# A change to a kernel

A Trainium2 kernel in raw Bass. Each change is traced through the code before it is run; then its result is given, and at the end why.

## The inputs

From the reference program:

~~~python
kernel_name = 'mk_flamingo_gated_d2_seqx_r4_9d2ee8'
~~~

The reference program's inputs, by name, type and shape:

~~~text
x: float32 [4, 512, 256]
ctx_1024: float32 [4, 512, 256]
g_xattn: float32 [2]
g_ffn: float32 [2]
L0_xattn_Wq: float32 [256, 256]
L0_xattn_bq: float32 [256]
L0_xattn_Wk: float32 [256, 256]
L0_xattn_bk: float32 [256]
L0_xattn_Wv: float32 [256, 256]
L0_xattn_bv: float32 [256]
L0_xattn_rel_emb: float32 [16, 249]
L0_ffn_W1: float32 [256, 1024]
L0_ffn_b1: float32 [1024]
L0_ffn_quantum_phases: float32 [1024]
L0_ffn_quantum_weights_real: float32 [1024]
L0_ffn_quantum_weights_imag: float32 [1024]
L0_ffn_W2: float32 [1024, 256]
L0_ffn_b2: float32 [256]
L1_xattn_Wq: float32 [256, 256]
L1_xattn_bq: float32 [256]
L1_xattn_Wk: float32 [256, 256]
L1_xattn_bk: float32 [256]
L1_xattn_Wv: float32 [256, 256]
L1_xattn_bv: float32 [256]
L1_xattn_Wo: float32 [256, 256]
L1_xattn_bo: float32 [256]
L1_ffn_ln_gamma: float32 [256]
L1_ffn_ln_beta: float32 [256]
L1_ffn_mu: float32 [256, 16, 16]
L1_ffn_scale: float32 [1]
L1_ffn_w1: float32 [16, 256, 64]
L1_ffn_b1: float32 [16, 64]
L1_ffn_w2: float32 [16, 64, 256]
L1_ffn_b2: float32 [16, 256]
~~~

## The kernel

This version passes the check below. Parts that the changes do not touch are left out, as marked.

~~~python
from contextlib import ExitStack
import concourse.bass as bass
from concourse import mybir
F32 = mybir.dt.float32
F32R = mybir.dt.float32r
BF16 = mybir.dt.bfloat16
FP16 = mybir.dt.float16
ALU = mybir.AluOpType
ACT = mybir.ActivationFunctionType
AX = mybir.AxisListType
P = 128
B, S, D = 4, 512, 256
H = 16
DH = D // H
TOK = B * S
NT = TOK // P
QT = S // P
KC = D // P
F = 1024
FT = F // P
E_, SL, HID = 16, 16, 64
ES = E_ * SL
# ... lines 23 to 60 left out
            def _(pool):
                for sem in self.sems:
                    pool.sem_clear(sem)
# ... lines 64 to 66 left out
    def sb(self, name, shape, dt=F32):
        return self.ctx.enter_context(self.nc.sbuf_tensor(name, shape, dt))
# ... lines 69 to 80 left out
    chain, sin_in, sin_out, tanh_done = s("ld_chain"), s("ld_sinin"), s("ld_sinout"), s("ld_tanh")
# ... lines 82 to 84 left out
        def sb(name, shape, dt=F32):
            return local.enter_context(nc.sbuf_tensor(name, shape, dt))
# ... lines 87 to 89 left out
        turned = [local.enter_context(nc.psum_tensor(f"turned{i}", [P, 512], F32)) for i in range(4)]
# ... lines 91 to 150 left out
            def _(pool):
                pool.memset(k.ident[:, :], 0.0).then_inc(zeroed, 1)
                pool.memset(antif[:, :], 0.0).then_inc(zeroed, 1)
                pool.memset(k.ones[:, :], 1.0).then_inc(zeroed, 1)
                pool.wait_ge(zeroed, 3)
                pool.affine_select(out=k.ident[:, :], in_=k.ident[:, :], compare_op=ALU.not_equal, fill=1.0,
                                   base=0, pattern=[[-1, P]], channel_multiplier=1).then_inc(diag, 1)
                pool.affine_select(out=antif[:, :], in_=antif[:, :], compare_op=ALU.not_equal, fill=1.0,
                                   base=1 - P, pattern=[[1, P]], channel_multiplier=1).then_inc(diag, 1)
                pool.wait_ge(diag, 2)
                pool.tensor_scalar(k.anti[:, :], antif[:, :], 1.0, 0.0, ALU.mult, ALU.add).then_inc(ident_done, 1)
                pool.tensor_scalar(k.identb[:, :], k.ident[:, :], 1.0, 0.0, ALU.mult, ALU.add).then_inc(ident_done, 1)
                pool.wait_ge(ident_done, 2)
            @block.tensor
            def _(pe):
                pe.wait_ge(diag, 2)
                pe.wait_ge(loaded, LOADS)
                for n in range(4):
                    for ic in range(KC):
                        for oc in range(KC):
                            last = pe.transpose(turned[n][:, ic * D + oc * P:ic * D + oc * P + P],
                                                wraw[:, n, oc, ic * P:ic * P + P], k.ident[:, :])
                    last.then_inc(wt_ready, 1)
# ... lines 174 to 176 left out
                def then(ins):
                    step[0] += 1
                    ins.then_inc(chain, 1)
                    dve.wait_ge(chain, step[0])
# ... lines 181 to 222 left out
    stats, aggr, eps_done, sd_done, rstd_done, normed, turned, taken = map(
        s, ("stats", "aggr", "eps", "sd", "rstd", "normed", "turned", "taken"))
    AHEAD_BANKS = 2 * KC
    with ExitStack() as local:
        def sb(n, shape, dt=F32):
            return local.enter_context(nc.sbuf_tensor(f"{name}_{n}", shape, dt))
        st = sb("st", [P, NT, 6])
# ... lines 230 to 233 left out
        xn = sb("xn", [P, 2, QT, D])
        bank = [[local.enter_context(nc.psum_tensor(f"{name}_bank{e}{c}", [P, S], F32)) for c in range(KC)]
                for e in range(2)]
# ... lines 237 to 263 left out
            def _(act):
                act.sem_inc(taken, AHEAD_BANKS)
                if norm:
                    act.wait_ge(eps_done, 1)
                    act.activation(sd[:, :], var[:, :], ACT.Sqrt).then_inc(sd_done, 1)
                with act.Fori(0, B // 2) as i:
                    for e in range(2):
                        for c in range(KC):
                            act.wait_ge(turned, i * 2 * KC + e * KC + c + 1 + AHEAD_BANKS)
                            act.activation(dst[:, c, bass.ds(i * 2 * S + e * S, S)], bank[e][c][:, :],
                                           ACT.Copy).then_inc(taken, 1)
            @block.tensor
            def _(pe):
                pe.sem_inc(turned, AHEAD_BANKS)
                with pe.Fori(0, B // 2) as i:
                    for e in range(2):
                        pe.wait_ge(normed, i * 2 * QT + e * QT + QT)
                        pe.wait_ge(taken, i * 2 * KC + e * KC + KC)
                        for c in range(KC):
                            for j in range(QT):
                                last = pe.transpose(bank[e][c][:, j * P:j * P + P],
                                                    xn[:, e, j, c * P:c * P + P], k.ident[:, :])
                            last.then_inc(turned, 1)
def project_phase(k, layer):
# ... lines 288 to 290 left out
    stored = [s(f"stored{u}") for u in range(2 * KC)]
# ... lines 292 to 294 left out
    scale = (DH ** -0.5, 1.0)
    moving = (k.hT, k.ctxT)
    RING = 2 * KC
    with ExitStack() as local:
        def sb(n, shape, dt=F32):
            return local.enter_context(nc.sbuf_tensor(f"pr{layer}_{n}", shape, dt))
# ... lines 301 to 305 left out
        bank = [local.enter_context(nc.psum_tensor(f"pr{layer}_bank{i}", [P, S], F32)) for i in range(RING)]
        vbank = [local.enter_context(nc.psum_tensor(f"pr{layer}_vbank{i}", [P, D], F32)) for i in range(2)]
# ... lines 308 to 374 left out
            def _(sp):
                for u in range(RING):
                    sp.sem_inc(stored[u], 16)
                with sp.Fori(0, B) as b:
                    for u, (w, c) in enumerate(units):
                        sp.wait_ge(low_done, b * RING + u + 1 + RING)
                        sp.dma_start(k.parts[w].ap()[:, c * P:c * P + P, bass.ds(b * S, S)].rearrange("n p t -> p n t"),
                                     part[:, u, :, :]).then_inc(stored[u], 16)
                for u in range(RING):
                    sp.wait_ge(stored[u], 16 * (B + 1))
def attention_phase(k, layer):
# ... lines 386 to 395 left out
    max_made, max_taken, scores_made, exp_done = map(s, ("maxmade", "maxtaken", "scores", "exp"))
# ... lines 397 to 399 left out
    ones_done = s("ones")
# ... lines 401 to 404 left out
    with ExitStack() as local:
        def sb(n, shape, dt=F32):
            return local.enter_context(nc.sbuf_tensor(f"at{layer}_{n}", shape, dt))
# ... lines 408 to 411 left out
        mx = sb("mx", [P, 2, NT])
# ... lines 413 to 439 left out
        with nc.Block() as block:
# ... lines 441 to 471 left out
            def _(pe):
                pe.sem_inc(pv_done, RING)
                def maxima(i, d, j):
                    buf, b = d // B % STACKS, d % B
                    if b == 0 and j == 0:
                        pe.wait_ge(stack_in[buf], i * (LOADS * 16) + (d // BODY + 1) * LOADS * 16)
                    g, m = divmod(j, MG)
                    if m == 0:
                        pe.wait_ge(max_taken, i * (BODY * MGU) + d * MGU + g + 1)
                    mm = pe.matmul(mbank[g % 2][:, m, :], qs[0:KROWS, buf, b * S + j * P:b * S + j * P + P],
                                   ks[0:KROWS, buf, b * S:b * S + S], start=True, stop=True)
                    if m == MG - 1:
                        mm.then_inc(max_made, 1)
# ... lines 485 to 500 left out
                def values(i, d, kt):
# ... lines 502 to 511 left out
                    for qt in range(QT):
                        pe.matmul(obank[buf][:, qt * 64:qt * 64 + VW], hi(buf, kt, qt), k.v[:, b * QT + kt, h, :],
                                  start=kt == 0 and qt == 0, stop=False, skip_group_check=True)
                        mm = pe.matmul(obank[buf][:, qt * 64:qt * 64 + VLO], remn[:, buf, kt, qt * P:qt * P + P],
                                       k.v[:, b * QT + kt, h, 0:VLO], start=False, stop=kt == QT - 1,
                                       skip_group_check=True)
# ... lines 518 to 528 left out
                def slot(i, c, now, ahead):
# ... lines 530 to 542 left out
            def _(act):
                act.sem_inc(exp_done, 2)
                act.sem_inc(out_taken, 2)
                def exp(i, d, kt):
# ... lines 547 to 561 left out
                def slot(i, c, now, ahead):
# ... lines 563 to 571 left out
            def _(dve):
                dve.sem_inc(max_taken, 2)
                def maxima(i, d, g):
                    dve.wait_ge(max_made, i * (BODY * MGU) + d * MGU + g + 1)
                    buf, t = d // B % 2, d % B * QT + g * MG
                    if biased:
                        dve.memset(tick[:, g:g + 1], 0.0)
                        for m in range(MG):
                            end = (g * MG + m) * P + S
                            last = slab[:, d // B % STACKS, end - 1:end]
                            back = bass.AP(slab, last.offset, [list(last.ap[0]), [-1, S]])
# ... lines 583 to 589 left out
                def negate(a, i, c, buf):
# ... lines 591 to 608 left out
                def slot(i, c, now, ahead):
# ... lines 610 to 619 left out
            def _(pool):
# ... lines 621 to 631 left out
                def remainders(i, d):
                    for kt in range(QT):
                        if not on_dve(d, kt):
                            pool.wait_ge(exp_done, i * (BODY * QT) + d * QT + kt + 1 + 2)
# ... lines 636 to 640 left out
                def slot(i, c, now, ahead):
# ... lines 642 to 649 left out
def combine(k, dve, chain_sem, start, t, out, gate):
    parts = k.oraw[:, t, :, 1:VW].rearrange("p h (n d) -> p h d n", n=3)
    dve.tensor_reduce(k.osum[:, t % 2, :, :], parts, AX.X, ALU.add).then_inc(chain_sem, 1)
    dve.reciprocal(k.orec[:, t % 2, :], k.oraw[:, t, :, 0]).then_inc(chain_sem, 1)
    dve.wait_ge(chain_sem, start + 2)
    rec = k.orec[:, t % 2, :].unsqueeze(2).to_broadcast([P, H, DH])
# ... lines 656 to 658 left out
def residual0_phase(k, a):
    nc = k.nc
    chain, w_in = k.sem("r0_chain"), k.sem("r0_w")
    with nc.Block() as block:
        @block.sync
        def _(sp):
            sp.dma_start(k.w1[:, :, :], a["L0_ffn_W1"].rearrange("(c p) f -> p c f", p=P)).then_inc(w_in, 16)
            sp.dma_start(k.w2[:, :, :], a["L0_ffn_W2"].rearrange("(c p) d -> p c d", p=P)).then_inc(w_in, 16)
            sp.wait_ge(w_in, 32)
        @block.vector
        def _(dve):
            n = 0
            for t in range(NT):
                o = k.o[:, t % 2, :]
                n = combine(k, dve, chain, n, t, o, None)
                dve.wait_ge(chain, n)
                dve.scalar_tensor_tensor(out=k.x[:, t, :], in0=o, scalar=k.gate[:, 0:1], in1=k.x[:, t, :],
                                         op0=ALU.mult, op1=ALU.add)
def residual1_phase(k):
    nc = k.nc
    chain, turned, turned_out, made, added = (k.sem("r1_" + n) for n in ("chain", "turned", "turnedout", "made", "added"))
    with ExitStack() as local:
        oT = local.enter_context(nc.sbuf_tensor("r1_oT", [P, 2, KC, P], F32))
        tb = [local.enter_context(nc.psum_tensor(f"r1_tb{i}", [P, KC, P], F32)) for i in range(2)]
        yb = [local.enter_context(nc.psum_tensor(f"r1_yb{i}", [P, D], F32)) for i in range(2)]
        with nc.Block() as block:
            @block.vector
            def _(dve):
                n = 0
                for t in range(NT + 2):
                    if t < NT:
                        if t >= 2:
                            dve.wait_ge(turned, t - 1)
                        n = combine(k, dve, chain, n, t, k.o[:, t % 2, :], None)
                    if t >= 2:
                        u = t - 2
                        dve.wait_ge(made, u + 1)
                        dve.scalar_tensor_tensor(out=k.x[:, u, :], in0=yb[u % 2][:, :], scalar=k.gate[:, 1:2],
                                                 in1=k.x[:, u, :], op0=ALU.mult, op1=ALU.add).then_inc(added, 1)
            @block.gpsimd
            def _(pool):
                for t in range(NT):
                    pool.wait_ge(added, t + 1)
                    pool.tensor_tensor(k.x[:, t, :], k.x[:, t, :], k.bob[:, :], ALU.add)
            @block.scalar
            def _(act):
                for t in range(NT):
                    act.wait_ge(turned, t + 1)
                    if t >= 2:
                        act.wait_ge(made, t - 1)
                    act.activation(oT[:, t % 2], tb[t % 2][:, :, :], ACT.Copy).then_inc(turned_out, 1)
            @block.tensor
            def _(pe):
                for t in range(NT + 1):
                    if t < NT:
                        pe.wait_ge(chain, 3 * t + 3)
                        if t >= 2:
                            pe.wait_ge(turned_out, t - 1)
                        for c in range(KC):
                            last = pe.transpose(tb[t % 2][:, c, :], k.o[:, t % 2, c * P:c * P + P], k.ident[:, :])
                        last.then_inc(turned, 1)
                    if t >= 1:
                        u = t - 1
                        pe.wait_ge(turned_out, u + 1)
                        if u >= 2:
                            pe.wait_ge(added, u - 1)
                        for c in range(KC):
                            last = pe.matmul(yb[u % 2][:, :], oT[:, u % 2, c, :], k.wt1[:, 3, c, :],
                                             start=c == 0, stop=c == KC - 1)
                        last.then_inc(made, 1)
def ffn_phase(k):
    nc = k.nc
    s = lambda n: k.sem("ff_" + n)
    h_made, turns_done, whole_done, frac_done, sin_done, mixed, act_done, y_made, y_taken = map(
        s, ("hmade", "turns", "whole", "frac", "sin", "mixed", "act", "ymade", "ytaken"))
    with ExitStack() as local:
        def sb(n, shape, dt=F32):
            return local.enter_context(nc.sbuf_tensor("ff_" + n, shape, dt))
        turns, whole, frac, sine, mix, hid = (sb(n, [P, 2, S]) for n in ("turns", "whole", "frac", "sine", "mix", "hid"))
        hb = [local.enter_context(nc.psum_tensor(f"ff_hb{i}", [P, S], F32)) for i in range(4)]
        yb = [local.enter_context(nc.psum_tensor(f"ff_yb{i}", [P, D], F32)) for i in range(QT)]
        with nc.Block() as block:
            @block.tensor
            def _(pe):
                pe.sem_inc(y_made, 2)
                with pe.Fori(0, B) as b:
                    def hidden(f):
                        pe.wait_ge(mixed, b * FT + f + 1)
                        for c in range(KC):
                            last = pe.matmul(hb[f % 4][:, :], k.w1[:, c, f * P:f * P + P],
                                             k.hT[:, c, bass.ds(b * S, S)], start=c == 0, stop=c == KC - 1)
                        last.then_inc(h_made, 1)
                    def second(f):
# ... lines 752 to 754 left out
                        for j in range(QT):
                            last = pe.matmul(yb[j][:, :], hid[:, f % 2, j * P:j * P + P], k.w2[:, f, :],
                                             start=f == 0, stop=f == FT - 1, skip_group_check=True)
                        last.then_inc(y_made, 1)
# ... lines 759 to 765 left out
            def _(act):
                with act.Fori(0, B) as b:
                    def sines(f):
                        act.wait_ge(frac_done, b * FT + f + 1)
                        act.activation(sine[:, f % 2, :], frac[:, f % 2, :], ACT.Sin, scale=SIN_SCALE)\
                            .then_inc(sin_done, 1)
                    def relus(f):
                        act.wait_ge(mixed, b * FT + f + 1 + 4)
                        act.wait_ge(y_made, b * FT + f + 1)
                        act.activation(hid[:, f % 2, :], mix[:, f % 2, :], ACT.Relu, bias=k.b1c[:, f:f + 1])\
                            .then_inc(act_done, 1)
                    for f in range(FT + 2):
                        if f < FT:
                            act.wait_ge(h_made, b * FT + f + 1)
                            act.activation(turns[:, f % 2, :], hb[f % 4][:, :], ACT.Identity,
                                           bias=k.phase[:, f:f + 1], scale=0.1 / TWO_PI).then_inc(turns_done, 1)
# ... lines 782 to 786 left out
            def _(dve):
                dve.sem_inc(mixed, 4)
                dve.sem_inc(y_taken, 1)
                with dve.Fori(0, B) as b:
                    def mixes(f):
# ... lines 792 to 794 left out
                        dve.scalar_tensor_tensor(out=mix[:, f % 2, :], in0=sine[:, f % 2, :],
                                                 scalar=k.coef[:, f:f + 1], in1=hb[f % 4][:, :],
                                                 op0=ALU.mult, op1=ALU.add).then_inc(mixed, 1)
                    for f in range(FT + 1):
                        if f < FT:
                            dve.wait_ge(turns_done, b * FT + f + 1)
                            dve.tensor_scalar(whole[:, f % 2, :], turns[:, f % 2, :], ROUND, ROUND,
                                              ALU.add, ALU.subtract).then_inc(whole_done, 1)
# ... lines 803 to 808 left out
                    for j in range(QT):
                        t = bass.ds(b * QT + j, 1)
                        xt = tile_of(k.x, t)
                        ins = dve.scalar_tensor_tensor(out=xt, in0=yb[j][:, :], scalar=k.gate[:, 2:3], in1=xt,
                                                       op0=ALU.mult, op1=ALU.add)
                        ins.then_inc(y_taken, 1)
            @block.gpsimd
            def _(pool):
                with pool.Fori(0, B) as b:
                    for j in range(QT):
                        pool.wait_ge(y_taken, b * QT + j + 2)
                        t = bass.ds(b * QT + j, 1)
                        xt = tile_of(k.x, t)
                        pool.tensor_tensor(xt, xt, k.b2b[:, :], ALU.add)
# ... lines 823 to 830 stand in the diff
        def sb(n, shape, dt=F32):
            return local.enter_context(nc.sbuf_tensor("mn_" + n, shape, dt))
        st = sb("st", [P, NT, 6])
        mv = sb("mv", [P, NT, 2])
        mv2 = sb("mv2", [P, NT, 2])
        var = sb("var", [P, 2, NT])
        sd = sb("sd", [P, 2, NT])
        rstd = sb("rstd", [P, 2, NT])
        norm2 = sb("norm2", [P, NT])
        norm = sb("norm", [P, NT])
        unit = sb("unit", [P, NT])
        junk = sb("junk", [P, D])
        xu = sb("xu", [P, 2, QT, D])
        sq = sb("sq", [P, KC, ES])
        munorm = sb("munorm", [P, ES])
        murec = sb("murec", [P, ES])
        mub = local.enter_context(nc.psum_tensor("mn_mub", [P, ES], F32))
        bank = [local.enter_context(nc.psum_tensor(f"mn_bank{i}", [P, S], F32)) for i in range(2 * KC)]
        with nc.Block() as block:
            @block.vector
            def _(dve):
                n = [0]
                def then(*instructions):
                    for ins in instructions:
                        n[0] += 1
# ... lines 856 to 862 stand in the diff
                dve.tensor_tensor(sq[:, :, :], k.mu[:, :, :], k.mu[:, :, :], ALU.mult).then_inc(mu_sq, 1)
                for m, (src, mvs) in enumerate(((k.x, mv), (k.xn, mv2))):
                    if m == 1:
                        stats(k.xn, mv2)
# ... lines 867 to 878 stand in the diff
                then(*[dve.tensor_tensor(k.mu[:, c, :], k.mu[:, c, :], murec[:, :], ALU.mult) for c in range(KC)])
                dve.wait_ge(sqrt_out, 4)
                then(dve.tensor_scalar(norm[:, :], norm[:, :], NORM_EPS, None, ALU.max))
                then(dve.reciprocal(unit[:, :], norm[:, :]))
                then(dve.tensor_scalar(unit[:, :], unit[:, :], k.scale[:, 0:1], None, ALU.mult))
                for t in range(NT):
# ... lines 885 to 891 stand in the diff
                for m in range(2):
                    act.wait_ge(sqrt_in, m + 1)
                    act.activation(sd[:, m, :], var[:, m, :], ACT.Sqrt).then_inc(sqrt_out, 1)
                act.wait_ge(mu_sum, 1)
                act.activation(munorm[:, :], mub[:, :], ACT.Sqrt).then_inc(sqrt_out, 1)
                for t in range(NT):
# ... lines 898 to 904 stand in the diff
                for b in range(B):
                    for c in range(KC):
                        act.wait_ge(turned, b * KC + c + 1)
                        act.activation(k.hT[:, c, b * S:b * S + S], bank[(b % 2) * KC + c][:, :], ACT.Copy)\
                            .then_inc(taken, 1)
            @block.tensor
            def _(pe):
                pe.wait_ge(mu_sq, 1)
                for c in range(KC):
                    last = pe.matmul(mub[:, :], k.ones[:, :], sq[:, c, :], start=c == 0, stop=c == KC - 1)
                last.then_inc(mu_sum, 1)
                for b in range(B):
                    pe.wait_ge(unit_done, b * QT + QT)
                    if b >= 2:
                        pe.wait_ge(taken, (b - 1) * KC)
                    for c in range(KC):
                        for j in range(QT):
# ... lines 922 to 931 stand in the diff
                sp.dma_start(k.gamma[:, :], row(a["L1_ffn_ln_gamma"])).then_inc(w_in, 16)
                sp.dma_start(k.beta[:, :], row(a["L1_ffn_ln_beta"])).then_inc(w_in, 16)
def experts_phase(k, a, out):
    nc = k.nc
# ... lines 936 to 947 stand in the diff
        def ps(n, shape, dt=F32):
# ... lines 949 to 1136 stand in the diff
        k.x = k.sb("x", [P, NT, D])
        k.gate = k.sb("gate", [P, 4])
        k.ident = k.sb("ident", [P, P])
        k.identb = k.sb("identb", [P, P], BF16)
        k.anti = k.sb("anti", [P, P], F32R)
        k.ones = k.sb("ones", [P, P])
        k.wt1 = k.sb("wt1", [P, 4, KC, D])
        k.bqk = k.sb("bqk", [P, 2, 2, KC])
        k.bvb = k.sb("bvb", [P, 2, D])
        k.bob = k.sb("bob", [P, D])
        k.b2b = k.sb("b2b", [P, D])
        k.b1c = k.sb("b1c", [P, FT])
        k.phase = k.sb("phase", [P, FT])
        k.coef = k.sb("coef", [P, FT])
        k.scale = k.sb("scale", [P, 1])
        k.b1e = k.sb("b1e", [HID, E_])
        k.ext_dram = nc.dram_tensor("ext_bias", (H, EXT), F32, kind="Internal")
        k.parts = [nc.dram_tensor(f"{w}_parts", (3, D, TOK), BF16, kind="Internal") for w in ("query", "key")]
        k.eo_dram = nc.dram_tensor("expert_out", (B, ES, D), F32, kind="Internal")
        k.ctxT = k.sb("ctxT", [P, KC, TOK])
        with nc.sbuf_tensor("v0", [P, NT, H, VW], BF16) as k.v:
            with nc.sbuf_tensor("hT0", [P, KC, TOK], F32) as k.hT, nc.sbuf_tensor("w0", [P, 3, KC, D], F32) as k.w0:
                with nc.sbuf_tensor("ctxin", [P, NT, D], F32) as k.ctxin:
                    load_phase(k, a)
                    turn_phase(k, "tc", k.ctxin, k.ctxT, False)
                turn_phase(k, "t0", k.x, k.hT, True)
                project_phase(k, 0)
            with nc.sbuf_tensor("oraw0", [P, NT, H, VW], F32) as k.oraw:
                attention_phase(k, 0)
                with nc.sbuf_tensor("o0", [P, 2, D], F32) as k.o, nc.sbuf_tensor("osum0", [P, 2, H, DH], F32) as k.osum, \
                        nc.sbuf_tensor("orec0", [P, 2, H], F32) as k.orec, \
                        nc.sbuf_tensor("w1", [P, KC, F], F32) as k.w1, nc.sbuf_tensor("w2", [P, FT, D], F32) as k.w2, \
                        nc.sbuf_tensor("hT1", [P, KC, TOK], F32) as k.hT:
                    residual0_phase(k, a)
                    turn_phase(k, "t1", k.x, k.hT, True)
                    ffn_phase(k)
        k.clear_sems()
        with nc.sbuf_tensor("v1", [P, NT, H, VW], BF16) as k.v:
            with nc.sbuf_tensor("hT2", [P, KC, TOK], F32) as k.hT:
                turn_phase(k, "t2", k.x, k.hT, True)
                project_phase(k, 1)
            with nc.sbuf_tensor("oraw1", [P, NT, H, VW], F32) as k.oraw:
                attention_phase(k, 1)
# ... lines 1180 to 1186 stand in the diff
            experts_phase(k, a, out)
_OUT = ((B, S, D), "float32")
def kernel(**inputs):
    import numpy as np
    from concourse import bacc
    from concourse.bass_utils import run_bass_kernel_spmd
    nc = bacc.Bacc("TRN2", target_bir_lowering=False, num_devices=1)
    arrays, a = {}, {}
    for name, value in inputs.items():
        array = np.ascontiguousarray(value)
        arrays[f"in_{name}"] = array
        a[name] = nc.dram_tensor(f"in_{name}", array.shape, mybir.dt.from_np(array.dtype), kind="ExternalInput").ap()
# ... lines 1199 to 1202 left out
~~~

## The check

Each version is built for the chip and then run in the instruction-level simulator with its race detector on. The run must end, and the outputs must be finite and agree with the reference within bounds. A version can fail by a data race, a semaphore race, a deadlock, NaN or inf, wrong values, a read of memory that it has not written, or a refusal by the build. The simulator fills memory that was never written with NaN and refuses most reads of bytes that still belong to an earlier tile.

## Change 1, to the kernel above

~~~diff
--- before.py
+++ after.py
@@ -823,8 +823,8 @@
 def norm_phase(k, a):
     nc = k.nc
     s = lambda n: k.sem("mn_" + n)
-    chain, sqrt_in, sqrt_out, scaled, squares, unit_done, turned, taken, done = map(
-        s, ("chain", "sqrtin", "sqrtout", "scaled", "squares", "unit", "turned", "taken", "done"))
+    chain, sqrt_in, sqrt_out, scaled, squares, unit_done, turned, taken = map(
+        s, ("chain", "sqrtin", "sqrtout", "scaled", "squares", "unit", "turned", "taken"))
     mu_sq, mu_sum, mu_done = s("musq"), s("musum"), s("mu")
     xn_at, w_in = s("xnat"), s("w")
     with ExitStack() as local:
@@ -856,7 +856,7 @@
                         ins.then_inc(chain, 1)
                     dve.wait_ge(chain, n[0])
                 def stats(src, mv):
-                    then(*[dve.bn_stats(st[:, t, :], src[:, t, 0:D]) for t in range(NT)])
+                    then(*[dve.bn_stats(st[:, t, :], src[:, t, :]) for t in range(NT)])
                     then(*[dve.bn_aggr(mv[:, t, :], st[:, t, :]) for t in range(NT)])
                 stats(k.x, mv)
                 dve.wait_ge(w_in, 48)
@@ -867,12 +867,12 @@
                     dve.tensor_scalar(var[:, m, :], mvs[:, :, 1], LN_EPS, None, ALU.add).then_inc(sqrt_in, 1)
                     dve.wait_ge(sqrt_out, m + 1)
                     then(dve.reciprocal(rstd[:, m, :], sd[:, m, :]))
-                    then(*[dve.tensor_scalar(k.xn[:, t, 0:D], src[:, t, 0:D], mvs[:, t, 0:1],
+                    then(*[dve.tensor_scalar(k.xn[:, t, :], src[:, t, :], mvs[:, t, 0:1],
                                              rstd[:, m, t:t + 1], ALU.subtract, ALU.mult) for t in range(NT)])
-                then(*[dve.tensor_tensor(k.xn[:, t, 0:D], k.xn[:, t, 0:D], k.gamma[:, :], ALU.mult)
+                then(*[dve.tensor_tensor(k.xn[:, t, :], k.xn[:, t, :], k.gamma[:, :], ALU.mult)
                        for t in range(NT)])
                 for t in range(NT):
-                    dve.tensor_tensor(k.xn[:, t, 0:D], k.xn[:, t, 0:D], k.beta[:, :], ALU.add).then_inc(xn_at, 1)
+                    dve.tensor_tensor(k.xn[:, t, :], k.xn[:, t, :], k.beta[:, :], ALU.add).then_inc(xn_at, 1)
                 dve.wait_ge(sqrt_out, 3)
                 then(dve.tensor_scalar(munorm[:, :], munorm[:, :], NORM_EPS, None, ALU.max))
                 then(dve.reciprocal(murec[:, :], munorm[:, :]))
@@ -885,7 +885,7 @@
                     b, j = divmod(t, QT)
                     if b >= 2 and j == 0:
                         dve.wait_ge(turned, KC * (b - 1))
-                    dve.tensor_scalar(xu[:, b % 2, j, :], k.xn[:, t, 0:D], unit[:, t:t + 1], None, ALU.mult)\
+                    dve.tensor_scalar(xu[:, b % 2, j, :], k.xn[:, t, :], unit[:, t:t + 1], None, ALU.mult)\
                         .then_inc(unit_done, 1)
             @block.scalar
             def _(act):
@@ -898,7 +898,7 @@
                     act.wait_ge(xn_at, t + 1)
                     if t:
                         act.wait_ge(squares, t)
-                    act.activation(junk[:, :], k.xn[:, t, 0:D], ACT.Square, accum_out=norm2[:, t:t + 1])\
+                    act.activation(junk[:, :], k.xn[:, t, :], ACT.Square, accum_out=norm2[:, t:t + 1])\
                         .then_inc(squares, 1)
                 act.wait_ge(squares, NT)
                 act.activation(norm[:, :], norm2[:, :], ACT.Sqrt).then_inc(sqrt_out, 1)
@@ -922,10 +922,6 @@
                             last = pe.transpose(bank[(b % 2) * KC + c][:, j * P:j * P + P],
                                                 xu[:, b % 2, j, c * P:c * P + P], k.ident[:, :])
                         last.then_inc(turned, 1)
-            @block.gpsimd
-            def _(pool):
-                pool.memset(k.xn[:, :, D:D + 1], 1.0).then_inc(done, 1)
-                pool.wait_ge(done, 1)
             @block.sync
             def _(sp):
                 sp.dma_start(k.mu[:, :, :], a["L1_ffn_mu"].rearrange("(c p) e s -> p c (e s)", p=P)).then_inc(w_in, 16)
@@ -936,12 +932,13 @@
     s = lambda n: k.sem("me_" + n)
     EC = ES // P
     EH = E_ // EC
-    lg_made, mx_done, mxT_made, mxT_out, rows_in = map(s, ("logits", "mx", "mxT", "mxTout", "rows"))
-    shifted, disp_done, comb_done = map(s, ("shifted", "disp", "comb"))
-    slot_made, rec_done, slot_norm, slotT_made, slotT_out = map(s, ("slot", "rec", "slotnorm", "slotT", "slotTout"))
-    hid_made, gelu_done, exp_made, exp_out, stored, back = map(s, ("hid", "gelu", "exp", "expout", "stored", "back"))
-    w_in, cst, comb_made, comb_rec, added, out_stored = map(s, ("w", "cst", "combmade", "combrec", "added", "outstored"))
-    so_one = s("soone")
+    lg_made, mx_done, exp_done = map(s, ("logits", "mx", "exp"))
+    disp_turned, disp_out, comb_turned, comb_out = map(s, ("dispT", "dispout", "combT", "combout"))
+    slot_made, slot_norm, slotT_made, slotT_out = map(s, ("slot", "slotnorm", "slotT", "slotTout"))
+    rec_done, sums_done = map(s, ("rec", "sums"))
+    hid_made, gelu_done, out_made, out_copied, stored, back = map(
+        s, ("hid", "gelu", "out", "outcopied", "stored", "back"))
+    w_in, ones_done, comb_made, added, out_stored = map(s, ("w", "ones", "combmade", "added", "outstored"))
     with ExitStack() as local:
         def sb(n, shape, dt=F32):
             return local.enter_context(nc.sbuf_tensor("me_" + n, shape, dt))
@@ -949,188 +946,210 @@
             return local.enter_context(nc.psum_tensor("me_" + n, shape, dt))
         ew1 = sb("ew1", [P, KC, E_, HID])
         ew2 = sb("ew2", [HID + 1, E_, D])
-        mx = sb("mx", [P, B, QT + EC])
-        mxT = sb("mxT", [B * (QT + EC), P])
-        rows = sb("rows", [1, B * (QT + EC), P])
-        ones = sb("ones", [1, P])
-        disp = sb("disp", [P, 2, QT, ES])
+        mxs = sb("mxs", [P, B, EC])
+        mxt = sb("mxt", [P, B, QT])
+        sums = sb("sums", [P, B, EC])
+        sumt = sb("sumt", [P, B, QT])
+        recs = sb("recs", [P, B, EC])
+        rect = sb("rect", [P, B, QT])
+        scale = sb("scale", [P, B, QT])
+        eslot = sb("eslot", [P, EC, S])
+        etok = sb("etok", [P, 2, QT, ES])
+        disp = sb("disp", [P, QT, ES])
         comb = sb("comb", [P, B, EC, S])
-        rec = sb("rec", [P, B, EC])
-        slot = sb("slot", [P, 2, D])
+        slot = sb("slot", [P, EC, D])
         slotT = sb("slotT", [P, KC, E_, B, SL])
         hid = sb("hid", [HID + 1, E_, B * SL])
         eo = sb("eo", [B * SL, E_, D])
-        so = sb("so", [P, B, EC, D + 1])
-        crec = sb("crec", [P, NT])
-        lga = ps("lga", [P, QT, ES])
-        lgb = ps("lgb", [P, EC, S])
-        acc = [ps(f"acc{i}", [P, 512]) for i in range(2)]
-        tp = [ps(f"tp{i}", [P, 512]) for i in range(2)]
-        def logits(pe, b, stop):
-            for j in range(QT):
-                t = b * QT + j
-                for c in range(KC):
-                    pe.matmul(lga[:, j, :], k.hT[:, c, t * P:t * P + P], k.mu[:, c, :],
-                              start=c == 0, stop=stop and c == KC - 1, skip_group_check=True)
-            for e in range(EC):
-                for c in range(KC):
-                    last = pe.matmul(lgb[:, e, :], k.mu[:, c, e * P:e * P + P], k.hT[:, c, b * S:b * S + S],
-                                     start=c == 0, stop=stop and c == KC - 1, skip_group_check=True)
-            return last
+        so = sb("so", [P, EC, B, D])
+        lgs = ps("lgs", [P, EC, S])
+        lgt = ps("lgt", [P, QT, ES])
+        tr = ps("tr", [P, 2, 512])
+        acc = ps("acc", [P, EC, D])
+        tp = ps("tp", [P, KC, EC, P])
+        hb = [tr[:, i, :] for i in range(2)]
+        ob = [lgs[:, 0, :], lgs[:, 1, :]]
+        cb = [tr[:, 0, :], tr[:, 1, :], lgt[:, 0:2, :].rearrange("p a s -> p (a s)"),
+              lgt[:, 2:4, :].rearrange("p a s -> p (a s)")]
         with nc.Block() as block:
             @block.tensor
             def _(pe):
-                for b in range(B):
+                def logits(b):
                     if b:
-                        pe.wait_ge(mx_done, 2 * b)
-                    logits(pe, b, True).then_inc(lg_made, 1)
-                pe.wait_ge(mx_done, 2 * B)
-                pe.transpose(tp[0][0:B * (QT + EC), 0:P], mx[:, :, :].rearrange("p b n -> p (b n)"),
-                             k.ident[:, :]).then_inc(mxT_made, 1)
-                pe.wait_ge(rows_in, 16)
-                pe.wait_ge(cst, 2)
-                for b in range(B):
+                        pe.wait_ge(exp_done, 2 * b - 1)
+                    for e in range(EC):
+                        for c in range(KC):
+                            last = pe.matmul(lgs[:, e, :], k.mu[:, c, e * P:e * P + P], k.hT[:, c, b * S:b * S + S],
+                                             start=c == 0, stop=c == KC - 1)
+                    last.then_inc(lg_made, 1)
                     if b:
-                        pe.wait_ge(disp_done, b)
-                        pe.wait_ge(comb_done, b)
-                    r0 = b * (QT + EC)
+                        pe.wait_ge(exp_done, 2 * b)
                     for j in range(QT):
                         t = b * QT + j
                         for c in range(KC):
-                            pe.matmul(lga[:, j, :], k.hT[:, c, t * P:t * P + P], k.mu[:, c, :],
-                                      start=c == 0, stop=False, skip_group_check=True)
-                        pe.matmul(lga[:, j, :], ones[:, :], rows[:, r0 + QT:r0 + QT + EC, :]
-                                  .rearrange("p n t -> p (n t)"), start=False, stop=True, skip_group_check=True)
+                            last = pe.matmul(lgt[:, j, :], k.hT[:, c, t * P:t * P + P], k.mu[:, c, :],
+                                             start=c == 0, stop=c == KC - 1)
+                    last.then_inc(lg_made, 1)
+                def turn_slots(b):
+                    pe.wait_ge(slot_norm, (b + 1) * EC)
+                    if b:
+                        pe.wait_ge(slotT_out, b)
                     for e in range(EC):
                         for c in range(KC):
-                            pe.matmul(lgb[:, e, :], k.mu[:, c, e * P:e * P + P], k.hT[:, c, b * S:b * S + S],
-                                      start=c == 0, stop=False, skip_group_check=True)
-                        last = pe.matmul(lgb[:, e, :], ones[:, :], rows[:, r0:r0 + QT, :]
-                                         .rearrange("p n t -> p (n t)"), start=False, stop=True,
-                                         skip_group_check=True)
-                    last.then_inc(shifted, 1)
-                    pe.wait_ge(disp_done, b + 1)
+                            last = pe.transpose(tp[:, c, e, :], slot[:, e, c * P:c * P + P], k.ident[:, :])
+                    last.then_inc(slotT_made, 1)
+                logits(0)
+                for b in range(B):
+                    pe.wait_ge(exp_done, 2 * b + 1)
+                    if b:
+                        pe.wait_ge(comb_out, b)
+                    for j in range(QT):
+                        for e in range(EC):
+                            last = pe.transpose(tr[:, j // 2, j % 2 * ES + e * P:j % 2 * ES + e * P + P],
+                                                eslot[:, e, j * P:j * P + P], k.ident[:, :])
+                    last.then_inc(disp_turned, 1)
+                    if b + 1 < B:
+                        logits(b + 1)
+                    if b:
+                        turn_slots(b - 1)
+                    pe.wait_ge(exp_done, 2 * b + 2)
+                    pe.wait_ge(disp_out, b + 1)
                     for e in range(EC):
-                        n = b * EC + e
-                        if n >= 2:
-                            pe.wait_ge(slot_norm, n - 1)
                         for j in range(QT):
-                            last = pe.matmul(acc[e][:, 0:D + 1], disp[:, b % 2, j, e * P:e * P + P],
-                                             k.xn[:, b * QT + j, :], start=j == 0, stop=j == QT - 1)
+                            last = pe.transpose(tr[:, e, j * P:j * P + P], etok[:, b % 2, j, e * P:e * P + P],
+                                                k.ident[:, :])
+                    last.then_inc(comb_turned, 1)
+                    if b:
+                        pe.wait_ge(slot_norm, b * EC)
+                    for e in range(EC):
+                        for j in range(QT):
+                            last = pe.matmul(acc[:, e, :], disp[:, j, e * P:e * P + P], k.xn[:, b * QT + j, :],
+                                             start=j == 0, stop=j == QT - 1)
                         last.then_inc(slot_made, 1)
-                    for e in range(EC):
-                        n = b * EC + e
-                        pe.wait_ge(slot_norm, n + 1)
-                        if n >= 2:
-                            pe.wait_ge(slotT_out, n - 1)
+                turn_slots(B - 1)
+                pe.wait_ge(slotT_out, B)
+                pe.wait_ge(comb_out, B)
+                pe.wait_ge(w_in, 64)
+                pe.wait_ge(ones_done, 1)
+                for e in range(E_ + 2):
+                    if e < E_:
+                        if e >= 2:
+                            pe.wait_ge(gelu_done, e - 1)
                         for c in range(KC):
-                            last = pe.transpose(tp[e][:, c * P:c * P + P], slot[:, e, c * P:c * P + P], k.ident[:, :])
-                        last.then_inc(slotT_made, 1)
-                pe.wait_ge(slotT_out, B * EC)
-                pe.wait_ge(w_in, 64)
-                for e in range(E_):
+                            last = pe.matmul(hb[e % 2][0:HID, 0:B * SL], ew1[:, c, e, :],
+                                             slotT[:, c, e, :, :].rearrange("p b s -> p (b s)"),
+                                             start=c == 0, stop=c == KC - 1)
+                        last.then_inc(hid_made, 1)
                     if e >= 2:
-                        pe.wait_ge(gelu_done, e - 1)
-                    for c in range(KC):
-                        last = pe.matmul(acc[e % 2][0:HID, 0:B * SL], ew1[:, c, e, :],
-                                         slotT[:, c, e, :, :].rearrange("p b s -> p (b s)"),
-                                         start=c == 0, stop=c == KC - 1)
-                    last.then_inc(hid_made, 1)
-                pe.wait_ge(cst, 2)
-                for e in range(E_):
-                    pe.wait_ge(gelu_done, e + 1)
-                    if e >= 2:
-                        pe.wait_ge(exp_out, e - 1)
-                    pe.matmul(tp[e % 2][0:B * SL, 0:D], hid[:, e, :], ew2[:, e, :], start=True, stop=True)\
-                        .then_inc(exp_made, 1)
+                        u = e - 2
+                        pe.wait_ge(gelu_done, u + 1)
+                        if u >= 2:
+                            pe.wait_ge(out_copied, u - 1)
+                        pe.matmul(ob[u % 2][0:B * SL, 0:D], hid[:, u, :], ew2[:, u, :], start=True, stop=True)\
+                            .then_inc(out_made, 1)
                 pe.wait_ge(gelu_done, E_)
-                pe.wait_ge(so_one, 1)
-                pe.wait_ge(back, 16 * B)
+                pe.wait_ge(back, 16 * EC)
                 for t in range(NT):
                     b, j = divmod(t, QT)
-                    if t >= 2:
-                        pe.wait_ge(added, t - 1)
+                    if t >= 4:
+                        pe.wait_ge(added, t - 3)
                     for e in range(EC):
-                        last = pe.matmul(acc[t % 2][:, 0:D + 1], comb[:, b, e, j * P:j * P + P], so[:, b, e, :],
+                        last = pe.matmul(cb[t % 4][:, 0:D], comb[:, b, e, j * P:j * P + P], so[:, e, b, :],
                                          start=e == 0, stop=e == EC - 1)
                     last.then_inc(comb_made, 1)
             @block.vector
             def _(dve):
-                dve.memset(ones[:, :], 1.0).then_inc(cst, 1)
-                dve.memset(hid[HID:HID + 1, :, :], 1.0).then_inc(cst, 1)
+                dve.memset(hid[HID:HID + 1, :, :], 1.0).then_inc(ones_done, 1)
+                def maxima(b):
+                    dve.wait_ge(lg_made, 2 * b + 1)
+                    dve.tensor_reduce(mxs[:, b, :], lgs[:, :, :], AX.X, ALU.max, negate=True).then_inc(mx_done, 1)
+                    dve.wait_ge(lg_made, 2 * b + 2)
+                    dve.tensor_reduce(mxt[:, b, :], lgt[:, :, :], AX.X, ALU.max, negate=True).then_inc(mx_done, 1)
+                maxima(0)
                 for b in range(B):
-                    dve.wait_ge(lg_made, b + 1)
-                    dve.tensor_reduce(mx[:, b, 0:QT], lga[:, :, :], AX.X, ALU.max, negate=True).then_inc(mx_done, 1)
-                    dve.tensor_reduce(mx[:, b, QT:QT + EC], lgb[:, :, :], AX.X, ALU.max, negate=True)\
-                        .then_inc(mx_done, 1)
-                for b in range(B):
+                    dve.wait_ge(disp_turned, b + 1)
+                    if b:
+                        dve.wait_ge(slot_made, b * EC)
+                    dve.tensor_copy(disp[:, :, :].rearrange("p j s -> p (j s)"),
+                                    tr[:, :, :].rearrange("p a s -> p (a s)")).then_inc(disp_out, 1)
+                    dve.reciprocal(recs[:, b, :], sums[:, b, :]).then_inc(rec_done, 1)
+                    if b + 1 < B:
+                        maxima(b + 1)
+                    if b:
+                        dve.wait_ge(slotT_made, b)
+                    dve.wait_ge(rec_done, b + 1)
                     for e in range(EC):
-                        n = b * EC + e
-                        dve.wait_ge(slot_made, n + 1)
-                        dve.reciprocal(rec[:, b, e:e + 1], acc[e][:, D:D + 1]).then_inc(rec_done, 1)
-                        dve.wait_ge(rec_done, n + 1)
-                        if n >= 2:
-                            dve.wait_ge(slotT_made, n - 1)
-                        dve.tensor_scalar(slot[:, e, :], acc[e][:, 0:D], rec[:, b, e:e + 1], None, ALU.mult)\
+                        dve.wait_ge(slot_made, b * EC + e + 1)
+                        dve.tensor_scalar(slot[:, e, :], acc[:, e, :], recs[:, b, e:e + 1], None, ALU.mult)\
                             .then_inc(slot_norm, 1)
+                dve.wait_ge(exp_done, 2 * B)
+                dve.reciprocal(rect[:, :, :], sumt[:, :, :]).then_inc(sums_done, 1)
+                dve.wait_ge(sums_done, 1)
+                dve.tensor_scalar(scale[:, :, :], rect[:, :, :], k.gate[:, 3:4], None, ALU.mult).then_inc(sums_done, 1)
                 for e in range(E_):
-                    dve.wait_ge(exp_made, e + 1)
-                    dve.tensor_copy(eo[:, e, :], tp[e % 2][0:B * SL, 0:D]).then_inc(exp_out, 1)
+                    dve.wait_ge(out_made, e + 1)
+                    dve.tensor_copy(eo[:, e, :], ob[e % 2][0:B * SL, 0:D]).then_inc(out_copied, 1)
+                dve.wait_ge(sums_done, 2)
                 for t in range(NT):
+                    b, j = divmod(t, QT)
                     dve.wait_ge(comb_made, t + 1)
-                    dve.reciprocal(crec[:, t:t + 1], acc[t % 2][:, D:D + 1]).then_inc(comb_rec, 1)
-                    dve.wait_ge(comb_rec, 2 * t + 1)
-                    dve.tensor_scalar(crec[:, t:t + 1], crec[:, t:t + 1], k.gate[:, 3:4], None, ALU.mult)\
-                        .then_inc(comb_rec, 1)
-                    dve.wait_ge(comb_rec, 2 * t + 2)
-                    dve.scalar_tensor_tensor(out=k.x[:, t, :], in0=acc[t % 2][:, 0:D], scalar=crec[:, t:t + 1],
+                    dve.scalar_tensor_tensor(out=k.x[:, t, :], in0=cb[t % 4][:, 0:D], scalar=scale[:, b, j:j + 1],
                                              in1=k.x[:, t, :], op0=ALU.mult, op1=ALU.add).then_inc(added, 1)
             @block.scalar
             def _(act):
-                act.wait_ge(mxT_made, 1)
-                act.activation(mxT[:, :], tp[0][0:B * (QT + EC), 0:P], ACT.Copy).then_inc(mxT_out, 1)
+                def take_slots(b):
+                    act.wait_ge(slotT_made, b + 1)
+                    for c in range(KC):
+                        last = act.activation(slotT[:, c, :, b, :], tp[:, c, :, :].rearrange("p h (e s) -> p (h e) s", s=SL),
+                                              ACT.Copy)
+                    last.then_inc(slotT_out, 1)
                 for b in range(B):
-                    act.wait_ge(shifted, b + 1)
+                    act.wait_ge(mx_done, 2 * b + 1)
+                    if b:
+                        act.wait_ge(disp_turned, b)
+                    for e in range(EC):
+                        last = act.activation(eslot[:, e, :], lgs[:, e, :], ACT.Exp, bias=mxs[:, b, e:e + 1],
+                                              accum_out=sums[:, b, e:e + 1])
+                    last.then_inc(exp_done, 1)
+                    act.wait_ge(mx_done, 2 * b + 2)
                     if b >= 2:
-                        act.wait_ge(slot_made, (b - 1) * EC)
-                    act.activation(disp[:, b % 2, :, :], lga[:, :, :], ACT.Exp).then_inc(disp_done, 1)
-                    act.activation(comb[:, b, :, :], lgb[:, :, :], ACT.Exp).then_inc(comb_done, 1)
-                    for e in range(EC):
-                        act.wait_ge(slotT_made, b * EC + e + 1)
-                        for c in range(KC):
-                            last = act.activation(slotT[:, c, e * EH:e * EH + EH, b, :],
-                                                  tp[e][:, c * P:c * P + P].rearrange("p (e s) -> p e s", e=EH),
-                                                  ACT.Copy)
-                        last.then_inc(slotT_out, 1)
+                        act.wait_ge(comb_turned, b - 1)
+                    for j in range(QT):
+                        last = act.activation(etok[:, b % 2, j, :], lgt[:, j, :], ACT.Exp, bias=mxt[:, b, j:j + 1],
+                                              accum_out=sumt[:, b, j:j + 1])
+                    last.then_inc(exp_done, 1)
+                    if b:
+                        take_slots(b - 1)
+                    act.wait_ge(comb_turned, b + 1)
+                    act.activation(comb[:, b, :, :], tr[:, :, :], ACT.Copy).then_inc(comb_out, 1)
+                take_slots(B - 1)
                 for e in range(E_):
                     act.wait_ge(hid_made, e + 1)
-                    act.activation(hid[0:HID, e, :], acc[e % 2][0:HID, 0:B * SL], ACT.Gelu, bias=k.b1e[:, e:e + 1])\
+                    act.activation(hid[0:HID, e, :], hb[e % 2][0:HID, 0:B * SL], ACT.Gelu, bias=k.b1e[:, e:e + 1])\
                         .then_inc(gelu_done, 1)
-            @block.gpsimd
-            def _(pool):
-                pool.memset(so[:, :, :, D:D + 1], 1.0).then_inc(so_one, 1)
             @block.sync
             def _(sp):
-                sp.dma_start(ew1[:, 0], a["L1_ffn_w1"][:, 0:P, :].rearrange("e p h -> p e h")).then_inc(w_in, 16)
-                sp.dma_start(ew1[:, 1], a["L1_ffn_w1"][:, P:D, :].rearrange("e p h -> p e h")).then_inc(w_in, 16)
+                for c in range(KC):
+                    sp.dma_start(ew1[:, c], a["L1_ffn_w1"][:, c * P:c * P + P, :].rearrange("e p h -> p e h"))\
+                        .then_inc(w_in, 16)
                 sp.dma_start(ew2[0:HID], a["L1_ffn_w2"].rearrange("e h d -> h e d")).then_inc(w_in, 16)
                 sp.dma_start(ew2[HID:HID + 1].rearrange("p e d -> p (e d)"),
                              a["L1_ffn_b2"].rearrange("(a e) d -> a (e d)", a=1)).then_inc(w_in, 16)
-                sp.wait_ge(mxT_out, 1)
-                sp.dma_start(rows[:, :, :].rearrange("p n t -> p (n t)"), mxT[:, :]).then_inc(rows_in, 16)
-                sp.wait_ge(exp_out, E_)
-                for b in range(B):
-                    sp.dma_start(k.eo_dram.ap()[b].rearrange("(e s) d -> s e d", s=SL),
-                                 eo[b * SL:b * SL + SL, :, :]).then_inc(stored, 16)
-                sp.wait_ge(stored, 16 * B)
-                for b in range(B):
-                    sp.dma_start(so[:, b, :, 0:D], k.eo_dram.ap()[b].rearrange("(c p) d -> p c d", p=P))\
+                for c in range(EC):
+                    sp.wait_ge(out_copied, (c + 1) * EH)
+                    for b in range(B):
+                        sp.dma_start(k.eo_dram.ap()[b, c * P:c * P + P, :].rearrange("(e s) d -> s e d", s=SL),
+                                     eo[b * SL:b * SL + SL, c * EH:c * EH + EH, :]).then_inc(stored, 16)
+                for c in range(EC):
+                    sp.wait_ge(stored, 16 * B * (c + 1))
+                    sp.dma_start(so[:, c], k.eo_dram.ap()[:, c * P:c * P + P, :].rearrange("b p d -> p b d"))\
                         .then_inc(back, 16)
-                for t in range(NT):
-                    sp.wait_ge(added, t + 1)
+                for t in range(0, NT, 2):
+                    sp.wait_ge(added, t + 2)
                     b, j = divmod(t, QT)
-                    sp.dma_start(out[b, j * P:j * P + P, :], k.x[:, t, :]).then_inc(out_stored, 16)
-                sp.wait_ge(out_stored, 16 * NT)
+                    sp.dma_start(out[b, j * P:(j + 2) * P, :].rearrange("(t p) d -> p t d", p=P), k.x[:, t:t + 2, :])\
+                        .then_inc(out_stored, 16)
+                sp.wait_ge(out_stored, 16 * NT // 2)
 def flamingo_kernel(nc, a, out):
     with ExitStack() as ctx:
         k = Core(nc, ctx)
@@ -1180,7 +1199,7 @@
                 with nc.sbuf_tensor("o1", [P, 2, D], F32) as k.o, nc.sbuf_tensor("osum1", [P, 2, H, DH], F32) as k.osum, \
                         nc.sbuf_tensor("orec1", [P, 2, H], F32) as k.orec:
                     residual1_phase(k)
-        with nc.sbuf_tensor("xn", [P, NT, D + 1], F32) as k.xn, nc.sbuf_tensor("hT3", [P, KC, TOK], F32) as k.hT, \
+        with nc.sbuf_tensor("xn", [P, NT, D], F32) as k.xn, nc.sbuf_tensor("hT3", [P, KC, TOK], F32) as k.hT, \
                 nc.sbuf_tensor("mu", [P, KC, ES], F32) as k.mu, nc.sbuf_tensor("gamma", [P, D], F32) as k.gamma, \
                 nc.sbuf_tensor("beta", [P, D], F32) as k.beta:
             norm_phase(k, a)
~~~

### Trace

1. The diff, in order.
 - norm_phase: the `done` semaphore and the gpsimd memset of `k.xn[:, :, D:D + 1]` go. `k.xn` shrinks to `[P, NT, D]`, and the slices `0:D` become `:`.
 - experts_phase, names: new semaphores `exp_done`, `disp_turned`, `disp_out`, `comb_turned`, `comb_out`, `sums_done` and others. New buffers `mxs`, `mxt`, `sums`, `sumt`, `recs`, `rect`, `scale`, `eslot`, `etok`.
 - PSUM: `lgs`, `lgt`, `tr`, `acc`, `tp`, with views `hb`, `ob`, `cb`.
 - PE, DVE, ACT and SP streams rewritten. The gpsimd memset of `so` goes, and `so` becomes `[P, EC, B, D]`.
 - flamingo_kernel: the `xn` shape.

2. Norm hunks. Does anything still need column D of `k.xn` or `so`? The matmuls now use `k.xn[:, b * QT + j, :]`, 256 wide, into `acc[:, e, :]`, also 256 wide. The sums come from `accum_out` instead. No printed line waits on `done` or `so_one` any more, so the removals close.

3. Space. EC = 256/128 = 2 and EH = 8. PSUM per partition: `lgs` 2*512*4 = 4 KiB, `lgt` 4*256*4 = 4 KiB, `tr` 4 KiB, `acc` 2*256*4 = 2 KiB, `tp` 2*2*128*4 = 2 KiB. The total is 16 KiB, exactly eight banks. In SBUF, `eslot` (4 KiB), `etok` (8) and `disp` (4) replace a `disp` of 8 KiB and `rows` of 24*128*4 = 12 KiB, so the use falls.

4. Logits and exponentials. Could PE overwrite `lgs` before ACT has read it? For b=1, `pe.wait_ge(exp_done, 2 * b - 1)` waits for 1, the `eslot` exponentials of b=0. `lgt` waits for 2. ACT waits `mx_done` 1 and 2 for b=0, so the DVE maxima precede it. For b=3 PE waits 5 and 6. These orders hold. `sums` is read by the reciprocal after `disp_turned` b+1, which PE posts after `exp_done` 2b+1.

5. `tr` is used twice per b. The disp transposes at b=1 wait `comb_out` 1. The comb transposes wait `disp_out` b+1, the DVE copy. ACT reads `tr` after `comb_turned` b+1. `disp` is overwritten only after `slot_made` b*EC, `eslot` after `disp_turned` b, and `etok` buffer 0 at b=2 after `comb_turned` 1. All close.

6. Can the streams lock? At b=0 PE turns disp after exp 1. DVE copies `tr`, then `maxima(1)` waits `lg_made` 3 and 4. PE's `logits(1)` needs exp 1 and 2; exp 2 needs `mx_done` 2 from `maxima(0)`, already issued. PE then reaches comb and acc. At b=1 `turn_slots(0)` needs `slot_norm` 2, which DVE gives at the end of its b=0. ACT's `take_slots(0)` needs `slotT_made` 1, posted before `comb_turned` 2. For b=3, `turn_slots(3)` follows the loop and needs `slot_norm` 8. No cycle appears.

7. `acc`. PE runs `for e in range(EC)`, four matmuls each, and `last.then_inc(slot_made, 1)` after each e. DVE runs `dve.wait_ge(slot_made, b * EC + e + 1)` and reads `acc[:, e, :]`. Where do the two halves lie? `acc` is one tensor of 2048 bytes per partition; e=0 takes bytes 0–1023 and e=1 bytes 1024–2047, so with eight full banks claimed both are in one bank.
 - Accumulation: the start at e=1 clears the bits of the bank, but group e=0 has ended, and its data stays. The values are safe.
 - Timing at b=0: after `slot_made` = 1, PE goes on without a wait to the four matmuls of e=1. DVE, released by value 1, reads `acc[:, 0, :]` on all partitions. DVE's earlier waits (`lg_made` 4, `rec_done` 1) are met before PE begins `acc`, since `logits(1)` precedes it in PE order, so DVE can be waiting there when value 1 arrives. Nothing orders the read against e=1's writes.
 - At b=3 no `maxima` call precedes, and DVE waits at `slot_made` 7 in the same way.
 - The Trainium skill's PSUM page states that a TensorE write and a VectorE read on one bank and quadrant collide even at disjoint columns. The suspicion stands. The version before gave each e its own tensor, `acc{i}` of 512 columns.

8. Are the other shared banks guarded? `tp` is turned whole before `slotT_made`, and refilled only after `slotT_out`. `ob` uses `lgs[:, 0]` and `lgs[:, 1]`, 2 KiB each, separate banks. `hb` uses the two `tr` banks. `cb` has four separate banks, reused after `added` t-3: at t=4 it waits 1, at t=15 it waits 12. No second collision here.

9. SP. For c=0, SP waits `out_copied` 8 and issues four stores; for c=1, it waits 16 and issues four more, all to `stored`. Only then comes `sp.wait_ge(stored, 16 * B * (c + 1))`, which for c=0 is 64 with up to 128 coming. Can 64 be met by increments of the second four? Yes: completion is per SDMA engine and not FIFO, and the skill's DMA page warns of a shared semaphore in just this form. The load `so[:, 0]` reads rows 0–127, written by the first four stores, so a partial count could pass it. At c=1 the wait for 128 is full. This is a second fault, reached well after the `acc` reads.

10. Tail. `back` is waited at its full 32, and `w_in` at 64 for four loads. Output goes in eight pairs, `added` t+2 = 2 … 16, and the final wait is 16*16//2 = 128, which equals eight DMAs. `scale` is waited through `sums_done` 2. These close.

11. Weighing. Two faults remain: the unordered DVE read of `acc[:, 0, :]` against PE writes to the same bank from the first batch, and the `stored` wait that mixed increments can meet, much later. The first recurs in all four batches, and the likely timing makes the overlap direct. The forecast is a PSUM bank conflict, with the semaphore race behind it.

Verdict before the run: it fails with a data race (chance of passing: 8 in 100).

### Result

The version failed with a data race.

~~~text
PsumBankConflict: PSUM bank conflict (core 0): DVE READ(me_acc) and the earlier PE WRITE(me_acc) both use PSUM bank 6, partitions 0-31, and nothing orders them: the earlier instruction is PE instruction #6274 and engine DVE is only synchronized with PE instructions through #6270.
Prior Instruction I-12203 :  PE Matmult out=[dt.float32@me_acc_set+256:[[512, 128], [1, 256]]] in=[dt.float32@xn_set+768:[[4096, 128], [1, 256]], dt.float32@me_disp_set+896:[[1024, 128], [1, 128]]] start_tensor_calc=False stop_tensor_calc=True tile_size=(128, 128) tile_position=(0, 0)  update:S[me_slot]++1
Current Instruction I-12500 : DVE TensorScalarPtr wait:S[me_slot]>=1 out=[dt.float32@me_slot_set:[[512, 128], [1, 256]]] in=[dt.float32@me_acc_set:[[512, 128], [1, 256]], dt.float32@me_recs_set:[[8, 128], [1, 1]]] op0=AluOpType.mult reverse0=False op1=AluOpType.bypass reverse1=False apply_transpose=False is_tensor_scalar_addr=False is_scalar_tensor_tensor=False is_tensor_tensor_scan=False negate_second_output=False  update:S[me_slotnorm]++1
~~~

## Trying a fix

Step 7 found it: DVE's `me_slot`>=1 covers PE through #6270, while #6274, the last e=1 matmul, may still be writing bank 6. In this fix both halves finish before DVE reads, and one wait for both supplies that. Step 9's early `stored` wait is mended by merging SP's loops.

~~~diff
--- before.py
+++ after.py
@@ -1079,6 +1079,6 @@
                         dve.wait_ge(slotT_made, b)
                     dve.wait_ge(rec_done, b + 1)
+                    dve.wait_ge(slot_made, (b + 1) * EC)
                     for e in range(EC):
-                        dve.wait_ge(slot_made, b * EC + e + 1)
                         dve.tensor_scalar(slot[:, e, :], acc[:, e, :], recs[:, b, e:e + 1], None, ALU.mult)\
                             .then_inc(slot_norm, 1)
@@ -1141,5 +1141,4 @@
                         sp.dma_start(k.eo_dram.ap()[b, c * P:c * P + P, :].rearrange("(e s) d -> s e d", s=SL),
                                      eo[b * SL:b * SL + SL, c * EH:c * EH + EH, :]).then_inc(stored, 16)
-                for c in range(EC):
                     sp.wait_ge(stored, 16 * B * (c + 1))
                     sp.dma_start(so[:, c], k.eo_dram.ap()[:, c * P:c * P + P, :].rearrange("b p d -> p b d"))\
~~~

PE posts both increments of a batch without a wait between them, so waiting for 2, 4, 6 and 8 adds no cycle, and the next batch's `slot_norm` wait guards the refill. On SP the second four stores now follow the wait for 64, which only the first four can meet. No space or count changes. The remaining risk is a fault in the expert or combine tail, which the failed run may not have reached. Chance of passing: 88 in 100.

The patched version passed the check.

The run confirms both edits together in the simulator; the patched version was not run on a chip. The first cures the bank conflict and gives up the overlap of DVE's e=0 scaling with PE's e=1 matmuls. The second holds the second four stores until the first four have completed; a `stored` semaphore for each c would keep that overlap. No run tested the `stored` hunk alone, so its need is not proven by a run.

## Why change 1 failed

The Trainium skill's PSUM page gives the rule: a TensorE write and a VectorE read in one bank and quadrant collide even at disjoint columns. A chip would be harmed whenever the two overlap in time (not run). Before the change, `acc0` and `acc1` were separate 512-column tensors, each a bank. For `stored`, an increment that a wait did not count is safe only if ordered after that wait or after the counted increments.

The trace in hindsight. The forecast was right. Step 7 decided it: one bank, a signal per half, and no wait between the halves. Its account of the first batch, where DVE can already be waiting when value 1 arrives, fits the pair that the message shows. Its reason, that `logits(1)` precedes `acc` in PE order, covers `lg_made` 4 but not `rec_done` 1: the reciprocal follows the `disp_out` copy on DVE, and PE does not wait for it before `acc`. The fault does not depend on that.

Step 9's second fault, the shared `stored` semaphore waited at 64 with up to 128 coming, follows from the code. The failing run stopped before it, and the patched version mends it along with the first, so no run shows whether the checker would have reported it. The failing result says nothing of the later steps that closed; the patched version, which leaves those lines unchanged, supports them in the simulator only.

To carry over. When separate PSUM tensors are merged into one, work out which slices share a 2 KiB bank, and check that each VectorE or ScalarE access released by one slice's signal is ordered, before or after, against the matmuls that write the other slices of that bank in the same 32-partition quadrants.
